# A change to a kernel

A Trainium2 kernel in raw Bass. Each change is traced through the code before it is run; then its result is given, and at the end why.

## The inputs

From the reference program:

~~~python
kernel_name = 'mk_gnn_preln_d4_gnn_r64_4ec2b2'
~~~

The reference program's inputs, by name, type and shape:

~~~text
x: float32 [100000, 32]
src: int32 [25000]
dst: int32 [25000]
edge_attr_16: float32 [25000, 16]
edge_attr_3: float32 [25000, 3]
L0_gnn_mu: float32 [32, 3]
L0_gnn_sigma: float32 [32, 3]
L0_gnn_W: float32 [32, 32]
L0_gnn_b: float32 [32]
L1_gnn_W1: float32 [64, 32, 32]
L1_gnn_R1: float32 [32, 32]
L1_gnn_b1: float32 [32]
L1_gnn_g1: float32 [32]
L1_gnn_be1: float32 [32]
L1_gnn_W2: float32 [64, 32, 32]
L1_gnn_R2: float32 [32, 32]
L1_gnn_b2: float32 [32]
L1_gnn_g2: float32 [32]
L1_gnn_be2: float32 [32]
L1_gnn_W3: float32 [64, 32, 32]
L1_gnn_R3: float32 [32, 32]
L1_gnn_b3: float32 [32]
L1_gnn_g3: float32 [32]
L1_gnn_be3: float32 [32]
L3_gnn_w1a: float32 [48, 96]
L3_gnn_b1a: float32 [96]
L3_gnn_w1b: float32 [96, 96]
L3_gnn_b1b: float32 [96]
L3_gnn_w2a: float32 [128, 48]
L3_gnn_b2a: float32 [48]
L3_gnn_w2b: float32 [48, 32]
L3_gnn_b2b: float32 [32]
~~~

## The kernel

This version passes the check below. Parts that the changes do not touch are left out, as marked.

~~~python
from contextlib import ExitStack
import concourse.bass as bass
from concourse import mybir
F32, BF16, I32 = mybir.dt.float32, mybir.dt.bfloat16, mybir.dt.int32
ACT, ALU, AX = mybir.ActivationFunctionType, mybir.AluOpType, mybir.AxisListType
N, F, E = 100000, 32, 25000
P, Q = 128, 4
BLOCKS = 50
EC = BLOCKS * P
EP = Q * EC
ROWS = EP // P
HR = ROWS // 2
FULL = E // P
REST = E - FULL * P
NB = N // Q // BLOCKS
NP = NB // 4
TW = F + 2
PADROW = N + Q * P
TN = N + Q * P + 32
SLOTS = TN * TW // 2
KS, K3 = 4, 64
DE, DH, DI = 16, 96, 48
LN_EPS = BN_EPS = 1e-5
SLOPE = 0.01
CH = 10
XP = 125
NT = N // XP // CH
BDS = ["W0", "R1", "R2", "R3"] + [f"w1x{j}" for j in range(3)] + [f"w1e{j}" for j in range(3)] \
    + [f"wcA{j}" for j in range(3)] + [f"wcB{j}" for j in range(3)] + ["w2aA", "w2aB", "w2bA", "w2bB"]
VECS = ["b0", "b1", "b2", "b3", "g1", "g2", "g3", "be1", "be2", "be3", "mu0", "mu1", "mu2", "sg0", "sg1", "sg2",
        "b2aA", "b2aB", "b2b", "bcA", "bcB", "eps", "a0", "c0", "a1", "c1", "a2", "c2", "a3", "c3"]
CONSTS = ["ident", "centre", "mean", "groups", "shift"]
def after(e, sem, n):
    if not isinstance(n, int) or n > 0:
        e.wait_ge(sem, n)
def each_block(e, step):
    for j in (1, 2):
        step(2 * j - 2, 0, j)
        step(2 * j - 1, 1, j)
    with e.Fori(3, BLOCKS // 2 + 1) as j:
        step(2 * j - 2, 0, j)
        step(2 * j - 1, 1, j)
def each_block_ahead(e, head, body):
    head(0, 0, 1)
    for j in (1, 2):
        head(2 * j - 1, 1, j)
        body(2 * j - 2, 0, j)
        head(2 * j, 0, j + 1)
        body(2 * j - 1, 1, j)
    with e.Fori(3, BLOCKS // 2) as j:
        head(2 * j - 1, 1, j)
        body(2 * j - 2, 0, j)
# ... lines 53 to 57 left out
def staged(e, *stages):
# ... lines 59 to 61 left out
        for lag, step in stages:
# ... lines 63 to 75 left out
def ln_centre(pe, s, n, t, i, g):
    after(pe, s["x" + n], i + 1)
    after(pe, s["h" + n], i)
    pe.matmul(t["cen"], g["centre"], t["x"], start=True, stop=True).then_inc(s["cen" + n], 1)
def ln_square(act, s, n, t, i):
    after(act, s["cen" + n], i + 1)
    act.activation(t["sq"], t["cen"], ACT.Square).then_inc(s["sq" + n], 1)
def ln_mean(pe, s, n, t, i, g):
    after(pe, s["sq" + n], i + 1)
    pe.matmul(t["var"], g["mean"], t["sq"], start=True, stop=True).then_inc(s["var" + n], 1)
def ln_root(act, s, n, t, i, g):
    after(act, s["var" + n], i + 1)
    act.activation(t["sd"], t["var"], ACT.Sqrt, bias=g["V"]["eps"]).then_inc(s["sd" + n], 1)
def bc(ap, n):
    return ap.unsqueeze(len(ap.shape)).broadcast_to(list(ap.shape) + [n])
# ... lines 91 to 96 left out
def sems(c, nc, phase, names):
    names = names.split()
    kept = {n: nc.alloc_semaphore(f"{phase}_{n}") for n in names if n[:3] == "got" or n[:4] == "sent"}
    s = {n: c.enter_context(nc.semaphore(f"{phase}_{n}")) for n in names if n not in kept}
    def zero():
        with nc.Block() as block:
            @block.gpsimd
            def _(e):
                for sem in s.values():
                    e.sem_clear(sem)
    c.callback(zero)
    return s | kept
def at(t, i, n=P):
    return t[:, bass.ds(i * n, n)]
def tiles(t, i):
    return t[:, :].rearrange("p (q b) -> p q b", q=Q)[:, :, bass.ds(i, 1)].rearrange("p q b -> p (q b)")
def copy(e, out, in_):
    return e.tensor_scalar(out, in_, 0.0, None, ALU.add)
LN = "x cen sq var sd rs h"
def ln_sems(n):
    return " ".join(a + n for a in LN.split())
def ln_tensor(pe, s, n, t, i, g):
    after(pe, s["x" + n], i + 1)
    after(pe, s["h" + n], i)
    pe.matmul(t["cen"], g["centre"], t["x"], start=True, stop=True).then_inc(s["cen" + n], 1)
    after(pe, s["sq" + n], i + 1)
    pe.matmul(t["var"], g["mean"], t["sq"], start=True, stop=True).then_inc(s["var" + n], 1)
def ln_scalar(act, s, n, t, i, g):
    after(act, s["cen" + n], i + 1)
    act.activation(t["sq"], t["cen"], ACT.Square).then_inc(s["sq" + n], 1)
    after(act, s["var" + n], i + 1)
    act.activation(t["sd"], t["var"], ACT.Sqrt, bias=g["V"]["eps"]).then_inc(s["sd" + n], 1)
# ... lines 129 to 133 left out
def stage_indices(e, s, st, k, j, table, i):
    e.tensor_copy(st[:, k, :], tiles(table, i)).then_inc(s[f"stg{k}"], 1)
    e.wait_ge(s[f"stg{k}"], 1)
    after(e, s[f"stg{k}"], j)
def gather(e, s, st, k, j, i, table, src, dst, used):
    after(e, used, i - 1)
    stage_indices(e, s, st, k, j, table, i)
    for q in range(Q):
        e.indirect_dma_start(dst[:, k, q, :], None, src, bass.IndirectOffsetOnAxis(ap=st[:, k, q:q + 1], axis=0)).then_inc(s[f"got{k}"], 16)
GATHER = "stg0 stg1 got0 got1"
def scan_phase(nc, g, tag, arrays):
    same, first, carry = g["same"], g["first"], g["carry"]
    n = len(arrays)
    with ExitStack() as c:
        s = sems(c, nc, tag, "scan x c copied")
# ... lines 149 to 170 left out
def setup(nc, g):
    a, V, BD, sb, psum = g["a"], g["V"], g["BD"], g["sb"], g["psum"]
    same, last, first, MSG, ident = g["same"], g["last"], g["first"], g["MSG"], g["ident"]
    srcflat, sameflat, lastflat = g["srcflat"], g["sameflat"], g["lastflat"]
    HS, HDW = g["HS"], g["HDW"][:, :, :, :].rearrange("p b w c -> p (b w c)")
    with ExitStack() as c:
        s = sems(c, nc, "in", "const clear zero idx idxw wts vec tails attr wide table pads xin0 xin1 xcp xout0 xout1 rowsf "
# ... lines 178 to 192 left out
        pt = psum(c, "pt", [P, 2, P])
# ... lines 194 to 389 left out
def degrees(nc, g):
    a, sb, psum, MSG, ident = g["a"], g["sb"], g["psum"], g["MSG"], g["ident"]
    scan_phase(nc, g, "cnt", [MSG])
    with ExitStack() as c:
        s = sems(c, nc, "deg", "fix eidx flat rows tr cnt pairs sd rd stg0 stg1 sent0 sent1")
        cr = sb(c, "cr", [HR, 2, P])
        pt = psum(c, "pt", [P, 2, P])
# ... lines 397 to 436 left out
            def step(i, k, j):
                after(e, s[f"sent{k}"], 64 * (j - 1))
                e.tensor_copy(pv[:, k], pairs[:, bass.ds(i, 1)].rearrange("p b q w -> p (b q) w")).then_inc(s[f"stg{k}"], 1)
                e.tensor_copy(st[:, k, :], tiles(g["slotI"], i)).then_inc(s[f"stg{k}"], 1)
                e.wait_ge(s[f"stg{k}"], 1)
                after(e, s[f"stg{k}"], 2 * j)
                for q in range(Q):
                    e.indirect_dma_start(slots, bass.IndirectOffsetOnAxis(ap=st[:, k, q:q + 1], axis=0), pv[:, k, q, :], None,
                                         bounds_check=SLOTS - 1, oob_is_err=False).then_inc(s[f"sent{k}"], 16)
# ... lines 446 to 448 left out
def layer0(nc, g):
    a, V, BD, sb, psum, ident = g["a"], g["V"], g["BD"], g["sb"], g["psum"], g["ident"]
    with ExitStack() as c:
        s = sems(c, nc, "l0", "const " + GATHER + " stf0 stf1 sts0 sts1 sent row0 row1 att0 att1 " + ln_sems("e")
                 + " xt gau g2 g3 ex m mw mwc sc eq cb ld ld2 ld3 addi sum av pad zi")
        xd = psum(c, "xd", [P, P])
# ... lines 455 to 457 left out
        gx, st, ss = sb(c, "gx", [P, 2, Q, F]), sb(c, "st", [P, 2, Q], I32), sb(c, "ss", [P, 2, Q], I32)
        x, sq, sd, h, m = (sb(c, n, [P, P]) for n in ("x", "sq", "sd", "h", "m"))
        att, gq, gs = sb(c, "att", [P, 2, P, 3]), sb(c, "gq", [P, 3, P]), sb(c, "gs", [P, P])
        row, S = sb(c, "row", [P, 2, Q * P]), sb(c, "S", [P, Q, Q * P])
        junk, sc, cb, ld = sb(c, "junk", [P, Q * P]), sb(c, "sc", [P, Q]), sb(c, "cb", [P, Q]), sb(c, "ld", [P, Q])
        mw, av, ai = sb(c, "mw", [P, Q, F]), sb(c, "av", [P, 2, Q, TW]), sb(c, "ai", [P, 2, Q], I32)
# ... lines 464 to 513 left out
        def _(e):
            def head(i, k, j):
                after(e, s[f"got{k}"], 64 * j)
                after(e, s["xe"], i)
                e.transpose(xd[:, :], gx[:, k, :, :], ident).then_inc(s["xt"], 1)
                ln_tensor(e, s, "e", t, i, g)
            def body(i, k, j):
# ... lines 521 to 531 left out
        def _(e):
            def head(i, k, j):
# ... lines 534 to 544 left out
            def body(i, k, j):
                after(e, s["mw"], i + 1)
                after(e, s["sum"], i)
                e.copy(mw[:, :, :], pw[:, :].rearrange("p (q f) -> p q f", q=Q)).then_inc(s["mwc"], 1)
                after(e, s["sum"], i + 1)
                after(e, s["sent"], 64 * (i - 1))
                e.wait_ge(s["pad"], 1)
                e.copy(av[:, k, :, 0:F], pe_[:, :, :]).then_inc(s["av"], 1)
            each_block_ahead(e, head, body)
        @block.vector
        def _(e):
            e.memset(av[:, :, :, :], 0.0).then_inc(s["pad"], 1)
            e.wait_ge(s["const"], 32)
            def head(i, k, j):
# ... lines 559 to 568 left out
            def body(i, k, j):
# ... lines 570 to 590 left out
def place(nc, g):
    V, sb, psum, ident, HS, HDW = g["V"], g["sb"], g["psum"], g["ident"], g["HS"], g["HDW"]
    with ExitStack() as c:
        s = sems(c, nc, "pl", GATHER + " stgd0 stgd1 tb0 tb1 xs0 xs1 xo0 xo1 yo0 yo1 et zt tc gc ptr hc " + ln_sems("e") + " " + ln_sems("z"))
        pxe, pxz = psum(c, "pxe", [P, 2, P]), psum(c, "pxz", [P, NB])
        cene, vare = psum(c, "cene", [P, 2 * P]), psum(c, "vare", [P, 2 * P])
        cenz, varz = psum(c, "cenz", [P, NB]), psum(c, "varz", [P, NB])
        gx, st = sb(c, "gx", [P, 2, 2, Q, TW]), sb(c, "st", [P, 2, 2, Q], I32)
        gc = sb(c, "gc", [P, 2, Q, F])
        tb, tc = sb(c, "tb", [NP, 2, Q, 4, TW]), sb(c, "tc", [NP, 4, Q, F])
        xe, sqe, sde, he = sb(c, "xe", [P, 2, 2 * P]), sb(c, "sqe", [P, 2 * P]), sb(c, "sde", [P, 2 * P]), sb(c, "he", [P, 2 * P])
        xz, sqz, sdz, hz = sb(c, "xz", [P, 2, NB]), sb(c, "sqz", [P, NB]), sb(c, "sdz", [P, NB]), sb(c, "hz", [P, 2, NB])
        tab = g["table"][0:N, :].rearrange("(q b p n) w -> b p q (n w)", q=Q, b=BLOCKS, p=NP)
        def te(k):
            return {"x": xe[:, k], "cen": cene[:, :], "sq": sqe[:, :], "var": vare[:, :], "sd": sde[:, :], "rs": sde[:, :], "h": he[:, :]}
# ... lines 606 to 670 left out
        def _(e):
            def step(i, k, j):
# ... lines 673 to 679 left out
                copy(e, tiles(g["cntS"], i), gx[:, k, 0, :, F + 1]).then_inc(s["ptr"], 1)
# ... lines 681 to 684 left out
                copy(e, HDW[:, bass.ds(i, 1)].rearrange("p b w c -> p (b w) c"), bc_first(he[:, P:2 * P], 2)).then_inc(s["hc"], 1)
            each_block(e, step)
    with ExitStack() as c:
        s = sems(c, nc, "ds", "m z sd r")
# ... lines 689 to 698 left out
            e.tensor_tensor(g["dinvS"][:, :], z[:, 0], z[:, 1], ALU.mult)
# ... lines 700 to 703 left out
def spline(nc, g, l):
    a, V, BD, sb, psum, ident = g["a"], g["V"], g["BD"], g["sb"], g["psum"], g["ident"]
    HS, MSG, basis = g["HS"], g["MSG"], g["basis"]
    with ExitStack() as c:
        s = sems(c, nc, f"sp{l}", "w " + GATHER + " yi0 yi1 yo0 yo1 ex ev lk ey hs hsd t1 t4 cf tt ttc y prod red m mw "
                 "zh zr zv zl zy st ag")
        px, pt = psum(c, "px", [P, P]), psum(c, "ptm", [P, P])
        ptt = psum(c, "ptt", [P, Q, P])
        py = [psum(c, f"py{n}", [P, 512]) for n in range(2)]
        pm, pz = psum(c, "pm", [P, P]), psum(c, "pz", [P, NB])
        Wl = sb(c, "Wl", [P, 16, F])
        gx, st = sb(c, "gx", [P, 2, Q, F]), sb(c, "st", [P, 2, Q], I32)
        v, lk, hs = sb(c, "v", [P, P]), sb(c, "lk", [P, P]), sb(c, "hs", [P, P])
# ... lines 717 to 726 left out
        def _(e):
# ... lines 728 to 730 left out
            def load(i, k, j):
                after(e, s["zy"], i - 1)
                e.dma_start(yz[:, k], g["yf"][bass.ds(i + (l - 1) * BLOCKS, 1)].rearrange("b p c -> (b p) c")).then_inc(s[f"yi{k}"], 16)
            def store(i, k, j):
                after(e, s["zy"], i + 1)
                e.dma_start(g["yf"][bass.ds(i + l * BLOCKS, 1)].rearrange("b p c -> (b p) c"), zv[:, k]).then_inc(s[f"yo{k}"], 16)
# ... lines 737 to 740 left out
        def _(e):
            e.wait_ge(s["w"], 64)
            def head(i, k, j):
                if l > 1:
# ... lines 745 to 747 left out
                    e.matmul(px[:, :], gx[:, k, :, :], ident, start=False, stop=True).then_inc(s["ex"], 1)
# ... lines 749 to 753 left out
                e.transpose(pt[:, :], hs[:, :], ident).then_inc(s["t1"], 1)
# ... lines 755 to 758 left out
            def body(i, k, j):
                after(e, s["ttc"], i + 1)
                for q in range(Q):
                    after(e, s["prod"], Q * i + q - 1)
                    e.matmul(py[q % 2][:, :], TT[:, k, q, :], Wl[:, :, :], start=True, stop=True).then_inc(s["y"], 1)
                after(e, s["red"], Q * (i + 1))
                after(e, s["mw"], i)
                e.transpose(pm[:, :], msg[:, :, :], ident).then_inc(s["m"], 1)
            each_block_ahead(e, head, body)
        @block.scalar
        def _(e):
            def head(i, k, j):
                after(e, s[f"yi{k}"], 16 * j)
                e.activation(yz[:, k], yz[:, k], ACT.Identity, bias=C, scale=A).then_inc(s["zh"], 1)
                if l > 1:
                    after(e, s["ex"], i + 1)
                    after(e, s["ey"], i)
                    e.activation(v[:, :], px[:, :], ACT.Identity, bias=V[f"b{l - 1}"]).then_inc(s["ev"], 1)
# ... lines 777 to 780 left out
                if l > 1:
# ... lines 782 to 784 left out
                    e.activation(hs[:, :], lk[:, :], ACT.Identity, bias=C, scale=A).then_inc(s["hs"], 1)
                after(e, s["tt"], i + 1)
                after(e, s["y"], Q * (i - 1))
                e.copy(TT[:, k], ptt[:, :, :]).then_inc(s["ttc"], 1)
            each_block(e, head)
        @block.vector
        def _(e):
            def head(i, k, j):
                if l > 1:
# ... lines 794 to 797 left out
                    e.tensor_tensor(lk[:, :], lk[:, :], at(HS, i), ALU.add).then_inc(s["ey"], 1)
                else:
                    after(e, s["t1"], i)
                    copy(e, hs[:, :], at(HS, i)).then_inc(s["hs"], 1)
                b0, b1, b2 = (basis[:, d].rearrange("p (q b) k -> p q b k", q=Q)[:, :, bass.ds(i, 1)].rearrange("p q b k -> p (q b) k") for d in range(3))
                after(e, s["prod"], Q * (i - 1))
                e.tensor_tensor(cf[:, k], bc(b1, KS), bc_mid(b0, KS), ALU.mult).then_inc(s["cf"], 1)
                if l > 1:
                    after(e, s["hs"], i + 1)
                    copy(e, at(HS, i), hs[:, :]).then_inc(s["hsd"], 1)
                after(e, s["t1"], i + 1)
                after(e, s["tt"], i)
                e.tensor_tensor(T4[:, :, :, :], bc_mid(pt[:, :].rearrange("p (q f) -> p q f", q=Q), KS), bc(b2, F), ALU.mult).then_inc(s["t4"], 1)
# ... lines 811 to 816 left out
                e.bn_stats(g["stats"][:, bass.ds(i, 1), :].rearrange("p b c -> p (b c)"), zv[:, k]).then_inc(s["st"], 1)
            def body(i, k, j):
                after(e, s["cf"], i + 1)
                after(e, s["m"], i)
                for q in range(Q):
# ... lines 822 to 824 left out
                    e.tensor_tensor(prod[:, q % 2], py[q % 2][:, :].rearrange("p (k f) -> p k f", f=F),
                                    bc(cf[:, k, q].rearrange("p a b -> p (a b)"), F), ALU.mult).then_inc(s["prod"], 1)
# ... lines 827 to 829 left out
                copy(e, at(MSG, i), pm[:, :]).then_inc(s["mw"], 1)
            each_block_ahead(e, head, body)
            e.wait_ge(s["st"], BLOCKS)
            e.bn_aggr(g["agg"][:, 0:2], g["stats"][:, :, :].rearrange("p b (t c) -> p (b t) c", c=3)).then_inc(s["ag"], 1)
def run_end(nc, g, l):
    V, BD, sb, psum, ident = g["V"], g["BD"], g["sb"], g["psum"], g["ident"]
    HDW, MSG, agg = g["HDW"], g["MSG"], g["agg"]
    with ExitStack() as c:
        s = sems(c, nc, f"re{l}", "mt t ag r0 r1 x v lk y ym st norm p q f n")
        pt, px, pg = psum(c, "pt", [P, 2, Q, F]), psum(c, "px", [P, 2, P]), psum(c, "pg", [P, 2])
        mt, ag = sb(c, "mt", [P, 2, P]), sb(c, "ag", [P, 2, Q, F])
        v, ym = sb(c, "v", [P, 2, 2, P]), sb(c, "ym", [P, 2, P])
        stats, sums = sb(c, "st2", [P, 2, BLOCKS, 6]), sb(c, "sums", [P, 2, 2])
        f = sb(c, "f", [P, 8])
        block = c.enter_context(nc.Block())
        def hdw(i):
            return HDW[:, bass.ds(i, 1)].rearrange("p b w c -> p (b w) c")
        @block.sync
        def _(e):
            def store(i, k, j):
                after(e, s["ag"], i + 1)
                e.dma_start(g["runs"][0:EP, :].rearrange("(q b p) f -> b p q f", q=Q, b=BLOCKS)[bass.ds(i, 1)].rearrange("b p q f -> (b p) q f"),
                            ag[:, k]).then_inc(s[f"r{k}"], 16)
            each_block(e, store)
            for k in range(2):
                e.wait_ge(s[f"r{k}"], 16 * (BLOCKS // 2))
        @block.tensor
        def _(e):
            def rows(i, k, j):
                after(e, s["mt"], i + 1)
                after(e, s["ag"], i - 1)
                e.transpose(pt[:, k].rearrange("p q f -> p (q f)"), mt[:, k, :], ident).then_inc(s["t"], 1)
            def states(i, k, j):
                after(e, s["ag"], i + 1)
                after(e, s["v"], i)
                e.matmul(px[:, :, :], BD[f"R{l}"], hdw(i), start=True, stop=False, skip_group_check=True)
                e.matmul(px[:, 0, :], ag[:, k, :, :], ident, start=False, stop=True, skip_group_check=True).then_inc(s["x"], 1)
            staged(e, (0, rows), (1, states))
            e.wait_ge(s["f"], 1)
            e.matmul(pg[:, :], g["groups"], f[:, 0:2], start=True, stop=True).then_inc(s["p"], 1)
        @block.scalar
        def _(e):
            def body(i, k, j):
                after(e, s["x"], i + 1)
                after(e, s["y"], i - 1)
                e.activation(v[:, k], px[:, :, :], ACT.Identity, bias=V[f"b{l}"]).then_inc(s["v"], 1)
            each_block(e, body)
# ... lines 877 to 879 left out
        def _(e):
            def carried(i, k, j):
                after(e, s["t"], i - 1)
                e.scalar_tensor_tensor(mt[:, k, :], at(g["first"], i), g["carry"][:, 0:1], at(MSG, i), ALU.mult, ALU.add).then_inc(s["mt"], 1)
            def means(i, k, j):
                after(e, s["t"], i + 1)
                after(e, s[f"r{k}"], 16 * (j - 1))
                after(e, s["x"], i - 1)
                e.tensor_tensor(ag[:, k], pt[:, k], bc(tiles(g["rcE"], i), F), ALU.mult).then_inc(s["ag"], 1)
            def leaky(i, k, j):
                after(e, s["v"], i + 1)
                if l < 3:
                    e.scalar_tensor_tensor(v[:, k], v[:, k], SLOPE, v[:, k], ALU.mult, ALU.max).then_inc(s["lk"], 1)
            def states(i, k, j):
                if l < 3:
                    after(e, s["lk"], i + 1)
                e.tensor_tensor(hdw(i), v[:, k], hdw(i), ALU.add).then_inc(s["y"], 1)
            def ends(i, k, j):
                after(e, s["y"], i + 1)
                after(e, s["st"], 2 * i)
                e.tensor_tensor(ym[:, :, :], hdw(i), bc_first(at(g["last"], i), 2), ALU.mult).then_inc(s["ym"], 1)
            def statistics(i, k, j):
                after(e, s["ym"], i + 1)
                for w in range(2):
                    e.bn_stats(stats[:, w, bass.ds(i, 1), :].rearrange("p b c -> p (b c)"), ym[:, w, :]).then_inc(s["st"], 1)
            staged(e, (3, leaky), (1, means), (3, states), (0, carried), (3, ends), (3, statistics))
            e.wait_ge(s["st"], 2 * BLOCKS)
            for w in range(2):
                e.bn_aggr(sums[:, w, :], stats[:, w].rearrange("p b (t c) -> p (b t) c", c=3)).then_inc(s["n"], 1)
            e.wait_ge(s["n"], 2)
            for w, (mean, var) in enumerate(((sums[:, 0, 0:1], sums[:, 0, 1:2]), (sums[:, 1, 0:1], sums[:, 1, 1:2]))):
                e.scalar_tensor_tensor(var, mean, mean, var, ALU.mult, ALU.add).then_inc(s["n"], 1)
            e.wait_ge(s["n"], 4)
            e.tensor_tensor(f[:, 2:4], sums[:, 0, :], sums[:, 1, :], ALU.subtract).then_inc(s["n"], 1)
# ... lines 914 to 920 left out
            e.tensor_scalar(f[:, 4:6], pg[:, :], 1.0 / N, None, ALU.mult).then_inc(s["q"], 1)
# ... lines 922 to 936 left out
            flat = HDW[:, :, :, :].rearrange("p b w c -> p (b w c)")
            e.tensor_scalar(flat, flat, V[f"a{l}"], V[f"c{l}"], ALU.mult, ALU.add).then_inc(s["norm"], 1)
def xsd_block(g, i):
    return g["xsd"][bass.ds(i, 1)].rearrange("b p c -> (b p) c")
# ... lines 941 to 947 stand in the diff
        v, hn, hm = sb(c, "v", [P, P]), sb(c, "hn", [P, P]), sb(c, "hm", [P, Q, F])
        x, sq, sd, h = sb(c, "x", [P, 2, 2 * P]), sb(c, "sq", [P, 2 * P]), sb(c, "sd", [P, 2 * P]), sb(c, "h", [P, 2 * P])
        xi = sb(c, "xi", [P, 2, 2 * P])
        def te(k):
            return {"x": x[:, k], "cen": cen[:, :], "sq": sq[:, :], "var": var[:, :], "sd": sd[:, :], "rs": sd[:, :], "h": h[:, :]}
        block = c.enter_context(nc.Block())
        @block.gpsimd
        def _(e):
            each_block(e, lambda i, k, j: gather(e, s, st, k, j, i, g["ptrI"], g["runs"], gx, s["ex"]))
# ... lines 957 to 1025 stand in the diff
        def _(e):
            def store(i, k, j):
                after(e, s["ag"], i + 1)
                e.dma_start(g["runs"][0:EP, :].rearrange("(q b p) f -> b p q f", q=Q, b=BLOCKS)[bass.ds(i, 1)].rearrange("b p q f -> (b p) q f"),
                            ag[:, k]).then_inc(s[f"r{k}"], 16)
            each_block(e, store)
            for k in range(2):
# ... lines 1033 to 1063 stand in the diff
        s = sems(c, nc, f"hg{n}", GATHER + " t hs hm m mw")
        pt, pm = psum(c, "pt", [P, P]), psum(c, "pm", [P, P])
        gx, st, hm = sb(c, "gx", [P, 2, Q, F]), sb(c, "st", [P, 2, Q], I32), sb(c, "hm", [P, Q, F])
        block = c.enter_context(nc.Block())
        @block.gpsimd
        def _(e):
            def step(i, k, j):
                after(e, s["hm"], i - 1)
                gather(e, s, st, k, j, i, g["ptrI"], g["runs"], gx, s["t"])
            each_block(e, step)
        @block.tensor
        def _(e):
            def step(i, k, j):
                after(e, s[f"got{k}"], 64 * j)
                after(e, s["hs"], i)
                e.transpose(pt[:, :], gx[:, k, :, :], ident).then_inc(s["t"], 1)
                after(e, s["hm"], i + 1)
                after(e, s["mw"], i)
                e.transpose(pm[:, :], hm[:, :, :], ident).then_inc(s["m"], 1)
            each_block(e, step)
        @block.vector
        def _(e):
            def step(i, k, j):
                after(e, s[f"got{k}"], 64 * j)
                after(e, s["m"], i)
                e.tensor_tensor(hm[:, :, :], gx[:, k], bc(tiles(g["dinvS"], i), F), ALU.mult).then_inc(s["hm"], 1)
                after(e, s["t"], i + 1)
                e.tensor_tensor(at(HS, i), pt[:, :], at(HS, i), ALU.add).then_inc(s["hs"], 1)
                after(e, s["m"], i + 1)
                copy(e, at(MSG, i), pm[:, :]).then_inc(s["mw"], 1)
            each_block(e, step)
def dense_end(nc, g):
    V, BD, sb, psum, ident = g["V"], g["BD"], g["sb"], g["psum"], g["ident"]
    with ExitStack() as c:
        s = sems(c, nc, "de", "yi0 yi1 xi0 xi1 oo0 oo1 y3 ab ga gb o ov o2 ot oc " + ln_sems("1") + " " + ln_sems("2"))
        cen1, var1, cen2, var2 = (psum(c, n, [P, NB]) for n in ("cen1", "var1", "cen2", "var2"))
        pa, pb, po = psum(c, "pa", [P, NB]), psum(c, "pb", [P, NB]), psum(c, "po", [P, NB])
        pt = psum(c, "pt", [NP, 4, P])
        y, xi, x = (g["MSG"][:, 2 * n * NB:2 * (n + 1) * NB].rearrange("p (k c) -> p k c", k=2) for n in range(3))
# ... lines 1103 to 1105 left out
        def t1(k):
# ... lines 1107 to 1112 left out
        def _(e):
            def load(i, k, j):
                after(e, s["x2"], i - 1)
                e.dma_start(y[:, k], g["yf"][bass.ds(i + 3 * BLOCKS, 1)].rearrange("b p c -> (b p) c")).then_inc(s[f"yi{k}"], 16)
                e.dma_start(xi[:, k], g["x0f"][bass.ds(i, 1)].rearrange("b p c -> (b p) c")).then_inc(s[f"xi{k}"], 16)
            def store(i, k, j):
                after(e, s["oc"], i + 1)
                e.dma_start(outv[bass.ds(i, 1)].rearrange("b p q w -> (b p) q w"), ot[:, k].rearrange("p q n f -> p q (n f)")).then_inc(s[f"oo{k}"], 16)
# ... lines 1121 to 1124 left out
        def _(e):
            def rows(i, k, j):
                after(e, s["o2"], i + 1)
                after(e, s["oc"], i)
                for n in range(4):
                    mm = e.transpose(pt[:, n, :], o[:, n * NP:(n + 1) * NP], ident)
                mm.then_inc(s["ot"], 1)
            def hidden(i, k, j):
                after(e, s["h2"], i + 1)
                after(e, s["gb"], i)
                e.matmul(pa[:, :], BD["w2aA"], sq2[:, :], start=True, stop=True)
                e.matmul(pb[:, :], BD["w2aB"], sq2[:, :], start=True, stop=True).then_inc(s["ab"], 1)
            def result(i, k, j):
                after(e, s["ga"], i + 1)
                after(e, s["gb"], i + 1)
                after(e, s["ov"], i)
                e.matmul(po[:, :], BD["w2bA"], ga[:, :], start=True, stop=False)
                e.matmul(po[:, :], BD["w2bB"], gb[:, :], start=False, stop=True).then_inc(s["o"], 1)
# ... lines 1143 to 1150 left out
        def _(e):
            def norm(i, k, j):
                after(e, s[f"yi{k}"], 16 * j)
                e.activation(y[:, k], y[:, k], ACT.Identity, bias=V["c3"], scale=V["a3"]).then_inc(s["y3"], 1)
# ... lines 1155 to 1160 left out
            def rows(i, k, j):
                after(e, s["ot"], i + 1)
                after(e, s[f"oo{k}"], 16 * (j - 1))
                e.copy(ot[:, k].rearrange("p q n f -> p n q f"), pt[:, :, :].rearrange("p n (q f) -> p n q f", q=Q)).then_inc(s["oc"], 1)
            def hidden(i, k, j):
                after(e, s["ab"], i + 1)
                after(e, s["o"], i)
                e.activation(ga[:, :], pa[:, :], ACT.Relu, bias=V["b2aA"]).then_inc(s["ga"], 1)
                e.activation(gb[:, :], pb[:, :], ACT.Relu, bias=V["b2aB"]).then_inc(s["gb"], 1)
            def result(i, k, j):
                after(e, s["o"], i + 1)
                after(e, s["ot"], i)
                e.activation(o[:, :], po[:, :], ACT.Identity, bias=V["b2b"]).then_inc(s["ov"], 1)
            staged(e, (0, norm),
                   (1, square1),
                   (4, rows),
                   (1, lambda i, k, j: ln_root(e, s, "1", t1(k), i, g)),
                   (3, hidden),
                   (2, square2),
                   (3, result),
                   (2, lambda i, k, j: ln_root(e, s, "2", t2(k), i, g)))
        @block.vector
        def _(e):
            def enter(i, k, j):
                after(e, s[f"xi{k}"], 16 * j)
                after(e, s["y3"], i + 1)
                e.tensor_tensor(y[:, k], xi[:, k], y[:, k], ALU.add).then_inc(s["x1"], 1)
            def hops(i, k, j):
                after(e, s["h1"], i + 1)
                after(e, s["o2"], i - 1)
                e.scalar_tensor_tensor(x[:, k], sq1[:, :], 0.25, y[:, k], ALU.mult, ALU.add).then_inc(s["x2"], 1)
            def result(i, k, j):
                after(e, s["ov"], i + 1)
                e.tensor_tensor(o[:, :], o[:, :], x[:, k], ALU.add).then_inc(s["o2"], 1)
            staged(e, (1, lambda i, k, j: ln_vector(e, s, "1", t1(k), i)),
                   (0, enter),
                   (3, result),
                   (1, hops),
                   (2, lambda i, k, j: ln_vector(e, s, "2", t2(k), i)))
# ... lines 1200 to 1206 stand in the diff
        gx, st = sb(c, "gx", [P, 2, Q, F]), sb(c, "st", [P, 2, Q], I32)
        hs, x, xi = sb(c, "hs", [P, P]), sb(c, "x", [P, 2, 2 * P]), sb(c, "xi", [P, 2, 2 * P])
        sq, sd, h = sb(c, "sq", [P, 2 * P]), sb(c, "sd", [P, 2 * P]), sb(c, "h", [P, 2 * P])
        atr, atf, h1 = sb(c, "atr", [P, 2, Q, F]), sb(c, "atf", [P, P]), sb(c, "h1", [P, 3, P])
        def te(k):
            return {"x": x[:, k], "cen": cen[:, :], "sq": sq[:, :], "var": var[:, :], "sd": sd[:, :], "rs": sd[:, :], "h": h[:, :]}
        block = c.enter_context(nc.Block())
        @block.gpsimd
        def _(e):
            each_block(e, lambda i, k, j: gather(e, s, st, k, j, i, g["ptrI"], g["runs"], gx, s["t"]))
        @block.sync
# ... lines 1218 to 1246 stand in the diff
                for n in range(3):
# ... lines 1248 to 1294 stand in the diff
        s = sems(c, nc, "nm", "bias xi0 xi1 mt t ag p g0 o ov o2 ot oc stg0 stg1 sent0 sent1")
        pt, ph = psum(c, "pt", [P, 2, P]), psum(c, "ph", [P, 2, P])
        po, pr = psum(c, "po", [P, P]), psum(c, "pr", [P, P])
        mt, ag, x = sb(c, "mt", [P, 2, P]), sb(c, "ag", [P, 2, Q, F]), sb(c, "x", [P, 2, 2 * P])
# ... lines 1299 to 1302 left out
        def _(e):
            def load(i, k, j):
                after(e, s["o2"], i - 1)
                e.dma_start(x[:, k], xsd_block(g, i)).then_inc(s[f"xi{k}"], 16)
            each_block(e, load)
        @block.gpsimd
        def _(e):
            def step(i, k, j):
                after(e, s["oc"], i + 1)
                after(e, s[f"sent{k}"], 64 * (j - 1))
                stage_indices(e, s, st, k, j, g["outI"], i)
                for q in range(Q):
                    e.indirect_dma_start(g["out"], bass.IndirectOffsetOnAxis(ap=st[:, k, q:q + 1], axis=0), ot[:, k, q, :], None,
                                         bounds_check=N - 1, oob_is_err=False).then_inc(s[f"sent{k}"], 16)
            each_block(e, step)
            for k in range(2):
# ... lines 1319 to 1330 stand in the diff
                for w, name in enumerate(("w2aA", "w2aB")):
# ... lines 1332 to 1379 stand in the diff
        def dram(name, shape, dt=F32):
            return nc.dram_tensor(name, shape, dt, kind="Internal").ap()
        used = {}
        def unique(name):
# ... lines 1384 to 1387 left out
        def psum(c, name, shape):
            return c.enter_context(nc.psum_tensor(unique(name), shape, F32))
# ... lines 1390 to 1400 left out
        g["HS"], g["MSG"] = sb(top, "HS", [P, EC]), sb(top, "MSG", [P, EC])
        g["HDW"] = sb(top, "HDW", [P, BLOCKS, 2, P])
        g["basis"] = sb(top, "basis", [P, 3, ROWS, KS])
        for n in ("srcE", "dstE", "lastE", "cntE", "cntS", "rcE", "dinvD", "dinvS"):
# ... lines 1405 to 1460 left out
~~~

## The check

Each version is built for the chip and then run in the instruction-level simulator with its race detector on. The run must end, and the outputs must be finite and agree with the reference within bounds. A version can fail by a data race, a semaphore race, a deadlock, NaN or inf, wrong values, a read of memory that it has not written, or a refusal by the build. The simulator fills memory that was never written with NaN and refuses most reads of bytes that still belong to an earlier tile. The race detector takes semaphore waits and drains, with what follows from them, as order. Queue order serves between TensorE's matmuls and transposes, except in the row-tile case below; on another engine it does not order a compute instruction's write after an earlier compute instruction's read, whatever the distance. It also counts as data races, when nothing orders them, two engines on one PSUM bank and 32-partition quadrant, reads included; two matmuls from different row tiles of one tiling mode into one bank and quadrant; and two Pool instructions in which different Q7 cores both read or both write the same 16 partitions, the cores being counted from each operand's start partition. A wait on an engine's compute instruction covers its earlier compute instructions. Most reads of SBUF or PSUM bytes last written under another tensor's name are refused, padding included.

## Change 1, to the kernel above

~~~diff
--- before.py
+++ after.py
@@ -941,7 +941,7 @@
 def hops_start(nc, g):
     V, BD, sb, psum, ident, HS, HDW, MSG = g["V"], g["BD"], g["sb"], g["psum"], g["ident"], g["HS"], g["HDW"], g["MSG"]
     with ExitStack() as c:
-        s = sems(c, nc, "hp", GATHER + " xi0 xi1 xo0 xo1 ex ev ey hn xd hc hd t1 hm m mw " + ln_sems("e"))
+        s = sems(c, nc, "hp", GATHER + " xi0 xi1 xo0 xo1 ex ev ey hn hc t1 hm m mw " + ln_sems("e"))
         px, pt, pm = psum(c, "px", [P, P]), psum(c, "pt", [P, P]), psum(c, "pm", [P, P])
         cen, var = psum(c, "cen", [P, 2 * P]), psum(c, "var", [P, 2 * P])
         gx, st = sb(c, "gx", [P, 2, Q, F]), sb(c, "st", [P, 2, Q], I32)
@@ -957,69 +957,81 @@
         @block.sync
         def _(e):
             def load(i, k, j):
-                after(e, s["xe"], 2 * (i - 1))
+                after(e, s["xe"], i - 1)
                 e.dma_start(xi[:, k], xsd_block(g, i)).then_inc(s[f"xi{k}"], 16)
             def store(i, k, j):
-                after(e, s["xe"], 2 * (i + 1))
-                after(e, s["cene"], i + 1)
+                after(e, s["xe"], i + 1)
                 e.dma_start(xsd_block(g, i), x[:, k]).then_inc(s[f"xo{k}"], 16)
             each_block_ahead(e, load, store)
             for k in range(2):
                 e.wait_ge(s[f"xo{k}"], 16 * (BLOCKS // 2))
         @block.tensor
         def _(e):
-            def step(i, k, j):
+            def sources(i, k, j):
                 after(e, s[f"got{k}"], 64 * j)
                 after(e, s["ev"], i)
                 e.matmul(px[:, :], BD["R3"], at(HS, i), start=True, stop=False)
                 e.matmul(px[:, :], gx[:, k, :, :], ident, start=False, stop=True).then_inc(s["ex"], 1)
-                after(e, s["xe"], 2 * (i + 1))
-                ln_tensor(e, s, "e", te(k), i, g)
+            def rows(i, k, j):
                 after(e, s["he"], i + 1)
                 after(e, s["hm"], i)
                 e.transpose(pt[:, :], h[:, 0:P], ident).then_inc(s["t1"], 1)
+            def messages(i, k, j):
                 after(e, s["hm"], i + 1)
                 after(e, s["mw"], i)
                 e.transpose(pm[:, :], hm[:, :, :], ident).then_inc(s["m"], 1)
-            each_block(e, step)
+            staged(e, (1, lambda i, k, j: ln_centre(e, s, "e", te(k), i, g)),
+                   (0, sources),
+                   (2, rows),
+                   (1, lambda i, k, j: ln_mean(e, s, "e", te(k), i, g)),
+                   (2, messages))
         @block.scalar
         def _(e):
-            def step(i, k, j):
+            def layer(i, k, j):
                 after(e, s["ex"], i + 1)
                 after(e, s["ey"], i)
                 e.activation(v[:, :], px[:, :], ACT.Identity, bias=V["b3"]).then_inc(s["ev"], 1)
+            def norm(i, k, j):
                 after(e, s["ey"], i + 1)
+                after(e, s["xe"], i)
                 e.activation(hn[:, :], v[:, :], ACT.Identity, bias=V["c3"], scale=V["a3"]).then_inc(s["hn"], 1)
-                ln_scalar(e, s, "e", te(k), i, g)
-            each_block(e, step)
+            staged(e, (1, lambda i, k, j: ln_square(e, s, "e", te(k), i)),
+                   (0, layer),
+                   (0, norm),
+                   (1, lambda i, k, j: ln_root(e, s, "e", te(k), i, g)))
         @block.vector
         def _(e):
-            def step(i, k, j):
-                after(e, s[f"xi{k}"], 16 * j)
-                after(e, s[f"xo{k}"], 16 * (j - 1))
-                e.tensor_tensor(x[:, k, P:2 * P], xi[:, k, P:2 * P], HDW[:, bass.ds(i, 1), 0, :].rearrange("p b c -> p (b c)"), ALU.add).then_inc(s["xe"], 1)
+            def layer(i, k, j):
                 after(e, s["ev"], i + 1)
                 after(e, s["hn"], i)
                 e.tensor_tensor(v[:, :], v[:, :], at(HS, i), ALU.add).then_inc(s["ey"], 1)
+            def messages(i, k, j):
+                after(e, s["t1"], i + 1)
+                after(e, s["m"], i)
+                e.tensor_tensor(hm[:, :, :], pt[:, :].rearrange("p (q f) -> p q f", q=Q), bc(tiles(g["dinvS"], i), F), ALU.mult).then_inc(s["hm"], 1)
+            def residual(i, k, j):
+                after(e, s[f"xi{k}"], 16 * j)
+                after(e, s[f"xo{k}"], 16 * (j - 1))
+                e.tensor_tensor(x[:, k, P:2 * P], xi[:, k, P:2 * P], HDW[:, bass.ds(i, 1), 0, :].rearrange("p b c -> p (b c)"), ALU.add)
                 after(e, s["hn"], i + 1)
                 e.tensor_tensor(x[:, k, 0:P], xi[:, k, 0:P], hn[:, :], ALU.add).then_inc(s["xe"], 1)
+            def states(i, k, j):
                 after(e, s["t1"], i)
                 after(e, s["hc"], i)
                 ln_vector(e, s, "e", te(k), i)
+            def keep(i, k, j):
                 after(e, s["he"], i + 1)
                 copy(e, at(HS, i), h[:, 0:P])
                 copy(e, HDW[:, bass.ds(i, 1), 0, :].rearrange("p b c -> p (b c)"), h[:, P:2 * P]).then_inc(s["hc"], 1)
-                after(e, s["t1"], i + 1)
-                after(e, s["m"], i)
-                e.tensor_tensor(hm[:, :, :], pt[:, :].rearrange("p (q f) -> p q f", q=Q), bc(tiles(g["dinvS"], i), F), ALU.mult).then_inc(s["hm"], 1)
+            def write(i, k, j):
                 after(e, s["m"], i + 1)
                 copy(e, at(MSG, i), pm[:, :]).then_inc(s["mw"], 1)
-            each_block(e, step)
+            staged(e, (3, write), (0, layer), (2, messages), (0, residual), (1, states), (1, keep))
 def hop_end(nc, g, n):
     sb, psum, ident, HDW, MSG = g["sb"], g["psum"], g["ident"], g["HDW"], g["MSG"]
     with ExitStack() as c:
         s = sems(c, nc, f"he{n}", "mt t ag r0 r1 x y")
-        pt, px = psum(c, "pt", [P, Q, F]), psum(c, "px", [P, P])
+        pt, px = psum(c, "pt", [P, 2, Q, F]), psum(c, "px", [P, 2, P])
         mt, ag = sb(c, "mt", [P, 2, P]), sb(c, "ag", [P, 2, Q, F])
         block = c.enter_context(nc.Block())
         @block.sync
@@ -1033,31 +1045,30 @@
                 e.wait_ge(s[f"r{k}"], 16 * (BLOCKS // 2))
         @block.tensor
         def _(e):
-            def head(i, k, j):
+            def rows(i, k, j):
                 after(e, s["mt"], i + 1)
-                after(e, s["ag"], i)
-                e.transpose(pt[:, :, :].rearrange("p q f -> p (q f)"), mt[:, k], ident).then_inc(s["t"], 1)
-            def body(i, k, j):
+                after(e, s["ag"], i - 1)
+                e.transpose(pt[:, k].rearrange("p q f -> p (q f)"), mt[:, k], ident).then_inc(s["t"], 1)
+            def states(i, k, j):
                 after(e, s["ag"], i + 1)
-                after(e, s["y"], i)
-                e.transpose(px[:, :], ag[:, k, :, :], ident).then_inc(s["x"], 1)
-            each_block_ahead(e, head, body)
+                after(e, s["y"], i - 1)
+                e.transpose(px[:, k], ag[:, k, :, :], ident).then_inc(s["x"], 1)
+            staged(e, (0, rows), (1, states))
         @block.vector
         def _(e):
-            def mt_block(i, k):
+            def carried(i, k, j):
                 after(e, s["t"], i - 1)
                 e.scalar_tensor_tensor(mt[:, k], at(g["first"], i), g["carry"][:, 0:1], at(MSG, i), ALU.mult, ALU.add).then_inc(s["mt"], 1)
-            def head(i, k, j):
-                mt_block(i, k)
+            def sums(i, k, j):
                 after(e, s["t"], i + 1)
                 after(e, s[f"r{k}"], 16 * (j - 1))
                 after(e, s["x"], i - 1)
-                e.tensor_tensor(ag[:, k], pt[:, :, :], bc(tiles(g["dinvD"], i), F), ALU.mult).then_inc(s["ag"], 1)
-            def body(i, k, j):
+                e.tensor_tensor(ag[:, k], pt[:, k], bc(tiles(g["dinvD"], i), F), ALU.mult).then_inc(s["ag"], 1)
+            def states(i, k, j):
                 after(e, s["x"], i + 1)
                 d = HDW[:, bass.ds(i, 1), 0, :].rearrange("p b c -> p (b c)")
-                e.tensor_tensor(d, px[:, :], d, ALU.add).then_inc(s["y"], 1)
-            each_block_ahead(e, head, body)
+                e.tensor_tensor(d, px[:, k], d, ALU.add).then_inc(s["y"], 1)
+            staged(e, (0, carried), (1, sums), (3, states))
 def hop_gather(nc, g, n):
     sb, psum, ident, HS, MSG = g["sb"], g["psum"], g["ident"], g["HS"], g["MSG"]
     with ExitStack() as c:
@@ -1200,7 +1211,7 @@
 def edge_mlp(nc, g):
     V, BD, sb, psum, ident, HS, HDW, MSG = g["V"], g["BD"], g["sb"], g["psum"], g["ident"], g["HS"], g["HDW"], g["MSG"]
     with ExitStack() as c:
-        s = sems(c, nc, "em", GATHER + " xi0 xi1 xo0 xo1 at0 at1 pad t hs xd hc att atc j h1 m mw " + ln_sems("e"))
+        s = sems(c, nc, "em", GATHER + " xi0 xi1 xo0 xo1 at0 at1 pad t hs hc att atc j h1 m mw " + ln_sems("e"))
         px, pat = psum(c, "px", [P, P]), psum(c, "pat", [P, P])
         cen, var = psum(c, "cen", [P, 2 * P]), psum(c, "var", [P, 2 * P])
         pj, pm = psum(c, "pj", [P, 3, P]), psum(c, "pm", [P, 2, P])
@@ -1218,29 +1229,28 @@
         def _(e):
             e.wait_ge(s["pad"], 2)
             def load(i, k, j):
-                after(e, s["xe"], 2 * (i - 1))
+                after(e, s["xe"], i - 1)
                 e.dma_start(xi[:, k], xsd_block(g, i)).then_inc(s[f"xi{k}"], 16)
                 after(e, s["att"], i - 1)
                 e.dma_start(atr[:, k, :, 0:DE], g["attr16"].rearrange("(q b p) d -> b p q d", q=Q, b=BLOCKS)[bass.ds(i, 1)]
                             .rearrange("b p q d -> (b p) q d")).then_inc(s[f"at{k}"], 16)
             def store(i, k, j):
-                after(e, s["xe"], 2 * (i + 1))
-                after(e, s["cene"], i + 1)
+                after(e, s["xe"], i + 1)
                 e.dma_start(xsd_block(g, i), x[:, k]).then_inc(s[f"xo{k}"], 16)
             each_block_ahead(e, load, store)
             for k in range(2):
                 e.wait_ge(s[f"xo{k}"], 16 * (BLOCKS // 2))
         @block.tensor
         def _(e):
-            def step(i, k, j):
+            def sources(i, k, j):
+                after(e, s[f"got{k}"], 64 * j)
+                after(e, s["hs"], i)
+                e.transpose(px[:, :], gx[:, k, :, :], ident).then_inc(s["t"], 1)
+            def attributes(i, k, j):
                 after(e, s[f"at{k}"], 16 * j)
                 after(e, s["atc"], i)
                 e.transpose(pat[:, :], atr[:, k, :, :], ident).then_inc(s["att"], 1)
-                after(e, s[f"got{k}"], 64 * j)
-                after(e, s["hs"], i)
-                e.transpose(px[:, :], gx[:, k, :, :], ident).then_inc(s["t"], 1)
-                after(e, s["xe"], 2 * (i + 1))
-                ln_tensor(e, s, "e", te(k), i, g)
+            def hidden(i, k, j):
                 after(e, s["he"], i + 1)
                 after(e, s["atc"], i + 1)
                 after(e, s["h1"], i)
@@ -1248,47 +1258,62 @@
                     e.matmul(pj[:, n, :], BD[f"w1x{n}"], h[:, 0:P], start=True, stop=False)
                     mm = e.matmul(pj[:, n, :], BD[f"w1e{n}"], atf[:, :], start=False, stop=True)
                 mm.then_inc(s["j"], 1)
+            def messages(i, k, j):
                 after(e, s["h1"], i + 1)
                 after(e, s["mw"], i)
                 for w, name in enumerate(("wcA", "wcB")):
                     for n in range(3):
                         mm = e.matmul(pm[:, w, :], BD[f"{name}{n}"], h1[:, n, :], start=(n == 0), stop=(n == 2))
                 mm.then_inc(s["m"], 1)
-            each_block(e, step)
+            staged(e, (1, lambda i, k, j: ln_centre(e, s, "e", te(k), i, g)),
+                   (0, sources),
+                   (2, hidden),
+                   (1, attributes),
+                   (1, lambda i, k, j: ln_mean(e, s, "e", te(k), i, g)),
+                   (2, messages))
         @block.scalar
         def _(e):
-            def step(i, k, j):
+            def attributes(i, k, j):
                 after(e, s["att"], i + 1)
                 after(e, s["j"], i)
                 e.copy(atf[:, :], pat[:, :]).then_inc(s["atc"], 1)
-                ln_scalar(e, s, "e", te(k), i, g)
+            def hidden(i, k, j):
                 after(e, s["j"], i + 1)
                 after(e, s["m"], i)
                 e.activation(h1[:, :, :], pj[:, :, :], ACT.Relu).then_inc(s["h1"], 1)
-            each_block(e, step)
+            staged(e, (1, lambda i, k, j: ln_square(e, s, "e", te(k), i)),
+                   (2, hidden),
+                   (1, attributes),
+                   (1, lambda i, k, j: ln_root(e, s, "e", te(k), i, g)))
         @block.vector
         def _(e):
             e.memset(atr[:, :, :, :], 0.0).then_inc(s["pad"], 1)
             e.wait_ge(s["pad"], 1)
             e.memset(atr[:, :, :, DE:DE + 1], 1.0).then_inc(s["pad"], 1)
-            def step(i, k, j):
-                d = HDW[:, bass.ds(i, 1), 0, :].rearrange("p b c -> p (b c)")
+            def d(i):
+                return HDW[:, bass.ds(i, 1), 0, :].rearrange("p b c -> p (b c)")
+            def sources(i, k, j):
+                after(e, s["t"], i + 1)
+                after(e, s["xe"], i)
+                e.tensor_tensor(hs[:, :], px[:, :], at(HS, i), ALU.add).then_inc(s["hs"], 1)
+            def residual(i, k, j):
                 after(e, s[f"xi{k}"], 16 * j)
                 after(e, s[f"xo{k}"], 16 * (j - 1))
-                e.scalar_tensor_tensor(x[:, k, P:2 * P], d, 0.25, xi[:, k, P:2 * P], ALU.mult, ALU.add).then_inc(s["xe"], 1)
-                after(e, s["t"], i + 1)
-                e.tensor_tensor(hs[:, :], px[:, :], at(HS, i), ALU.add).then_inc(s["hs"], 1)
+                e.scalar_tensor_tensor(x[:, k, P:2 * P], d(i), 0.25, xi[:, k, P:2 * P], ALU.mult, ALU.add)
                 after(e, s["hs"], i + 1)
                 e.scalar_tensor_tensor(x[:, k, 0:P], hs[:, :], 0.25, xi[:, k, 0:P], ALU.mult, ALU.add).then_inc(s["xe"], 1)
+            def states(i, k, j):
                 after(e, s["j"], i)
                 after(e, s["hc"], i)
                 ln_vector(e, s, "e", te(k), i)
+            def keep(i, k, j):
                 after(e, s["he"], i + 1)
-                copy(e, d, h[:, P:2 * P]).then_inc(s["hc"], 1)
+                copy(e, d(i), h[:, P:2 * P]).then_inc(s["hc"], 1)
+            def write(i, k, j):
                 after(e, s["m"], i + 1)
                 copy(e, at(MSG, i), pm[:, 0, :])
                 copy(e, at(HS, i), pm[:, 1, :]).then_inc(s["mw"], 1)
-            each_block(e, step)
+            staged(e, (3, write), (0, sources), (0, residual), (1, states), (1, keep))
 def node_mlp(nc, g):
     V, BD, sb, psum, ident, HDW = g["V"], g["BD"], g["sb"], g["psum"], g["ident"], g["HDW"]
     with ExitStack() as c:
@@ -1319,12 +1344,13 @@
                 e.wait_ge(s[f"sent{k}"], 64 * (BLOCKS // 2))
         @block.tensor
         def _(e):
-            def step(i, k, j):
+            def means(i, k, j):
                 after(e, s["mt"], 2 * (i + 1))
                 after(e, s["ag"], i)
                 for w in range(2):
                     mm = e.transpose(pt[:, w, :], mt[:, w, :], ident)
                 mm.then_inc(s["t"], 1)
+            def hidden(i, k, j):
                 after(e, s["ag"], i + 1)
                 after(e, s["g0"], 2 * i)
                 d = HDW[:, bass.ds(i, 1), 0, :].rearrange("p b c -> p (b c)")
@@ -1332,48 +1358,54 @@
                     e.matmul(ph[:, w, :], BD[name], d, start=True, stop=False)
                     mm = e.matmul(ph[:, w, :], ag[:, w, :, :], ident, start=False, stop=True)
                 mm.then_inc(s["p"], 1)
+            def result(i, k, j):
                 after(e, s["g0"], 2 * (i + 1))
                 after(e, s["ov"], i)
                 e.matmul(po[:, :], BD["w2bA"], gh[:, 0, :], start=True, stop=False)
                 e.matmul(po[:, :], BD["w2bB"], gh[:, 1, :], start=False, stop=True).then_inc(s["o"], 1)
+            def rows(i, k, j):
                 after(e, s["o2"], i + 1)
                 after(e, s["oc"], i)
                 e.transpose(pr[:, :], o2[:, :], ident).then_inc(s["ot"], 1)
-            each_block(e, step)
+            staged(e, (1, hidden), (0, means), (2, rows), (1, result))
         @block.scalar
         def _(e):
             e.wait_ge(s["bias"], 2)
-            def step(i, k, j):
+            def hidden(i, k, j):
                 after(e, s["p"], i + 1)
                 after(e, s["o"], i)
                 for w in range(2):
                     e.activation(gh[:, w, :], ph[:, w, :], ACT.Relu, bias=bias[:, w:w + 1]).then_inc(s["g0"], 1)
+            def result(i, k, j):
                 after(e, s["o"], i + 1)
                 after(e, s["o2"], i)
                 e.activation(o[:, :], po[:, :], ACT.Identity, bias=V["b2b"]).then_inc(s["ov"], 1)
+            def rows(i, k, j):
                 after(e, s["ot"], i + 1)
                 after(e, s[f"sent{k}"], 64 * (j - 1))
                 e.copy(ot[:, k], pr[:, :].rearrange("p (q f) -> p q f", q=Q)).then_inc(s["oc"], 1)
-            each_block(e, step)
+            staged(e, (1, hidden), (2, rows), (1, result))
         @block.vector
         def _(e):
             e.tensor_tensor(bias[:, 0:1], V["b2aA"], V["bcA"], ALU.add).then_inc(s["bias"], 1)
             e.tensor_tensor(bias[:, 1:2], V["b2aB"], V["bcB"], ALU.add).then_inc(s["bias"], 1)
-            def step(i, k, j):
+            def carried(i, k, j):
                 after(e, s["t"], i)
                 for w, m in enumerate((g["MSG"], g["HS"])):
                     e.scalar_tensor_tensor(mt[:, w, :], at(g["first"], i), g["carry"][:, w:w + 1], at(m, i), ALU.mult, ALU.add).then_inc(s["mt"], 1)
+            def means(i, k, j):
                 after(e, s["t"], i + 1)
                 after(e, s["p"], i)
                 r = tiles(g["rcE"], i)
                 for w in range(2):
                     ins = e.tensor_tensor(ag[:, w], pt[:, w, :].rearrange("p (q f) -> p q f", q=Q), bc(r, F), ALU.mult)
                 ins.then_inc(s["ag"], 1)
+            def result(i, k, j):
                 after(e, s["ov"], i + 1)
                 after(e, s[f"xi{k}"], 16 * j)
                 after(e, s["ot"], i)
                 e.tensor_tensor(o2[:, :], o[:, :], x[:, k, P:2 * P], ALU.add).then_inc(s["o2"], 1)
-            each_block(e, step)
+            staged(e, (0, carried), (0, means), (1, result))
 def build(nc, a, out):
     top = ExitStack()
     with top:
~~~

### Trace

1. The hunks, in order.
- hops_start: semaphores `xd`, `hd` dropped; `xe` now counts once per block; sync waits rescaled and the `cene` wait in `store` removed; PE, ACT and DVE steps split into `staged` stages; `norm` gains `after(xe, i)`.
- hop_end: `pt` becomes [P,2,Q,F] and `px` becomes [P,2,P], both indexed by `k`; PE waits relaxed to `ag >= i-1` and `y >= i-1`; staged orders.
- edge_mlp: `xd` dropped; the same `xe` recount; staged orders; `sources` on DVE gains `after(xe, i)`.
- node_mlp: steps split into stages; waits unchanged.

2. The body of `staged` is left out. Its printed line `for lag, step in stages` and its uses suggest that at tick t each stage runs for block t-lag, in list order. The steps below use that reading.

3. hop_end, PSUM geometry. `pt` holds 2×4×32×4 B = 1024 B per partition, and `px` holds 2×128×4 B = 1024 B. The Trainium skill, "PSUM — Partial Sum Buffer", gives a bank as 2 KiB and says a different address in the same bank and quadrant still collides. So `pt[:,0]` and `pt[:,1]` share a bank if the tensor starts on a bank boundary. The same holds for `px`. All accesses cover 128 partitions. The allocator's placement is not printed.

4. hop_end, `pt`. PE writes it in `rows(i)` after `mt >= i+1` and `ag >= i-1`. DVE reads it in `sums(i)` after `t >= i+1`, then increments `ag`.
- The DVE tick order is carried(t), sums(t-1), states(t-3).
- rows(1) needs `mt >= 2`, and `after(ag, 0)` emits no wait. carried(1) meets it at DVE tick 1.
- The next DVE instruction is sums(0), which needs only `t >= 1` and reads `pt[:,0]`.
- Does anything order rows(1) against sums(0)? PE tick 1 runs rows(1) before states(0), so the `ag >= 1` wait of states(0) comes too late. sums(0) waits on `t >= 1` only, which rows(0) meets. Its `r0` and `x` waits have counts 0 and -1 and are dropped.
- The PE write of `pt[:,1]` and the DVE read of `pt[:,0]` are therefore unordered, in one bank.
- Middle trip: rows(25) is released by carried(25) and `ag >= 24`, which covers sums(23). PE's earlier states(23) also needs only `ag >= 24`. sums(24) follows carried(25) and waits `t >= 25` and `x >= 23`. The pair is unordered again.

5. The passing run_end has the same `pt` shape and the same `after(e, s["ag"], i - 1)`, so the difference must be found.
- Its DVE order puts `(1, means)` before `(0, carried)`. means(t-1) precedes carried(t) on the queue.
- rows(t) waits `mt >= t+1`, and a wait on carried(t) covers the earlier means(t-1). The read of the other half is finished before PE writes.
- means(t) waits `t >= t+1`, which orders the other direction.
- In hop_end the list is `(0, carried), (1, sums)`, which reverses that order and removes the cover. The careful ordering in run_end agrees with both halves lying in one bank. The conflict of step 4 stands.

6. hop_end, `px`. PE states(i) waits `ag >= i+1` and `y >= i-1`. DVE states(i) reads `px[:,k]` at tick i+3.
- PE states(1) writes `px[:,1]` after sums(1), which runs at DVE tick 2, with no `y` wait.
- DVE states(0) runs at tick 3 after sums(2). sums(2) waits `x >= 1`, which covers PE states(0) only.
- PE states(1) and DVE states(0) are unordered in one bank, a second conflict.
- Deadlock check: PE states(i) needs DVE states(i-2) at tick i+1, which follows sums(i). sums(i) needs rows(i) at PE tick i, and carried(i+1) needs rows(i-1). No cycle forms.

7. hops_start, counts. `xe` increments once per block, on the second write of `residual`. `ln_centre` waits `xe >= i+1`, which covers both halves of `x[:,k]`.
- `load(i)` waits `xe >= i-1`, so residual(i-2) has read `xi[:,k]`.
- `store(i)` only reads `x`, so the removed `cene` wait guarded no write by the store itself.
- Is `x[:,k]` rewritten in residual(i+2) before centre(i) has read it? states(i) runs at DVE tick i+1, and `ln_vector` is left out, though it consumes `cen`. PE order also helps: residual(i+2) waits `hn`, which follows `ex` of sources(i+2), issued on PE after centre(i). That chain closes it.

8. hops_start, buffers.
- `v`: ACT layer(i) waits `ey >= i`. Its write follows the read by norm(i-1) on the same engine. Besides `got{k}`, sources(i) waits only `ev >= i`, so the order comes from elsewhere. PE tick i runs centre(i-1) first, which waits `xe >= i`, and residual(i-1) waited `hn >= i`. Ordered.
- `hn`: the new `after(xe, i)` guards the rewrite.
- `sq`: square(i) waits `cen >= i+1`. centre(i) waited `he >= i`, which lies after mean(i-1).
- `h`: states(i) waits `t1 >= i` and `hc >= i`. rows(i-1) runs at PE tick i+1, after centre(i) and sources(i+1), and needs `hm >= i-1` from DVE tick i. Reachable.
- `HS` block i: keep(i) writes after `he >= i+1`, downstream of sources(i) and layer(i).
- Progress: messages(t-2) on PE needs `mw >= t-2`, from write(t-3) first in DVE tick t, which needs PE tick t-1. mean(t-1) needs square(t-1), first in ACT tick t. No cycle appears.

9. edge_mlp.
- `hs` is guarded by the new `after(xe, i)`.
- hidden(t-2) on PE needs `he >= t-1` from DVE tick t-1 and `atc >= t-1` from ACT tick t-1.
- ACT attributes(t-1) needs `j >= t-1` and `att >= t`, both issued in PE tick t before mean(t-1). root follows it.
- DVE states(t-1) needs `j >= t-1` from PE tick t, which is reachable.
- keep(i) overwrites `d(i)` after `he`, downstream of residual(i).
- write(i) overwrites `HS` block i long after sources(i), chained through `m`.
- `pm` and `pj` have one reader each, guarded by `mw` and `h1`. No fault is seen.

10. node_mlp. Buffers are single and the waits are unchanged.
- PE tick t runs hidden(t-1), which needs `ag >= t` from DVE tick t-1, then means(t), which needs carried(t).
- rows(t-2) needs `o2 >= t-1` from DVE tick t-1.
- ACT result(t-1) needs `o2 >= t-1`. DVE result(t-1) needs `ot >= t-1`, from rows(t-2) in PE tick t.
- `x[:,k]` loads wait `o2 >= i-1`. This function closes.

11. Weighing. No new operand is illegal, and PSUM growth stays inside one bank per tensor. hops_start shows no fault on the printed lines. The first fault expected is in the first hop_end: the transpose into `pt[:,1]` against the DVE read of `pt[:,0]`, unordered on every schedule from block 1. The `px` conflict follows. The forecast is a data race by PSUM bank conflict, resting on the reading of `staged` and on both halves sharing a bank.

Verdict before the run: it fails with a data race (chance of passing: 10 in 100).

### Result

The version failed with a data race.

~~~text
PsumBankConflict: PSUM bank conflict (core 0): DVE READ(pt_8) and the earlier PE WRITE(pt_8) both use PSUM bank 0, partitions 0-31, and nothing orders them: the earlier instruction is PE instruction #4737 and engine DVE is only synchronized with PE instructions through #4736.
Prior Instruction I-9332 :  PE Matmult wait:S[he1_mt]>=2 out=[dt.float32@pt_8_set+128:[[256, 128], [1, 128]]] in=[dt.float32@consts_set:[[640, 128], [1, 128]], dt.float32@mt_4_set+128:[[256, 128], [1, 128]]] start_tensor_calc=True stop_tensor_calc=True is_transpose=True tile_size=(128, 128) tile_position=(0, 0)  update:S[he1_t]++1
Current Instruction I-9399 : DVE TensorTensor wait:S[he1_t]>=1 out=[dt.float32@ag_4_set:[[256, 128], [1, 128]]] in=[dt.float32@pt_8_set:[[256, 128], [1, 128]], dt.float32@dinvD_set:[[200, 128], [50, 4], [0, 32]]] op=AluOpType.mult  update:S[he1_ag]++1
~~~

## Trying a fix

Step 4 found it, and step 5 the missing cover: I-9332 is rows(1), released by he1_mt>=2, and I-9399 is sums(0), on he1_t>=1, both on pt_8 in bank 0. DVE knows PE through #4736, not #4737. Step 6's px pair is mended too.

~~~diff
--- before.py
+++ after.py
@@ -1052,5 +1052,5 @@
             def states(i, k, j):
                 after(e, s["ag"], i + 1)
-                after(e, s["y"], i - 1)
+                after(e, s["y"], i)
                 e.transpose(px[:, k], ag[:, k, :, :], ident).then_inc(s["x"], 1)
             staged(e, (0, rows), (1, states))
@@ -1069,5 +1069,5 @@
                 d = HDW[:, bass.ds(i, 1), 0, :].rearrange("p b c -> p (b c)")
                 e.tensor_tensor(d, px[:, k], d, ALU.add).then_inc(s["y"], 1)
-            staged(e, (0, carried), (1, sums), (3, states))
+            staged(e, (1, sums), (3, states), (0, carried))
 def hop_gather(nc, g, n):
     sb, psum, ident, HS, MSG = g["sb"], g["psum"], g["ident"], g["HS"], g["MSG"]
~~~

The `mt` wait of rows(i) now covers sums(i-1), and `y >= i` puts the read by DVE states(i-1) before PE states(i). That read comes at DVE tick i+2 and needs rows(i+1), which PE issues before states(i), so no cycle appears. This rests on the likely reading of `staged`. The remaining risk is a hidden fault in the later edge_mlp or node_mlp, whose printed waits recount clean. Chance of passing: 86 in 100.

The patched version passed the check.

The run confirms that hop_end passes with both edits and that no second fault shows in the simulator; the patched version was not run on a chip. It does not test either edit alone. The patch cures the fault. It gives up PE and DVE overlap on the two halves of `pt` and `px`, which a shared bank forbids anyway, and puts back the old `y` wait. Order `(2, states), (1, sums), (0, carried)` with `y >= i - 1` would likely serve too.

## Why change 1 failed

The rule comes from the Trainium skill, "PSUM — Partial Sum Buffer": two engines on one bank and quadrant collide even at disjoint columns. A chip would be harmed whenever the two overlap, with status 1004 and mostly wrong reads.

Before the change, `after(e, s["ag"], i)` in `head` and `after(e, s["y"], i)` in `body` held each PE write until DVE had read the previous block.

The trace in hindsight. The forecast was right. Steps 3 to 5 decided it, naming the reported pair.

Step 4, "states(23) also needs only `ag >= 24`": it also waits `y >= 22`, which does not cover sums(24) either.

Step 7, "That chain closes it": the `hn` wait precedes only the write of `x[:, k, 0:P]`. The earlier write of `x[:, k, P:2 * P]` is covered by `ev >= i + 3` in layer(i+2).

Step 10, "Buffers are single": `x`, `ot` and `st` are indexed by `k` and have two halves.

Step 2 guessed the left-out `staged`, step 3 the placement, and steps 7 to 9 leaned on `ln_vector`. The message fits the guessed order and settles the shared bank for `pt`. The `px` conflict of step 6 was mended together with the first, so no run reported it. The patched version keeps the hunks of hops_start, edge_mlp and node_mlp as changed, and they passed together with it.

To carry over. When a PSUM tensor is double-buffered by an index `k` and the producer's wait is relaxed by one block, compute whether both halves fall in one 2 KiB bank. If they do, and the accesses share a 32-partition quadrant, check that a wait orders the TensorE write of one half against the other engine's read of the other half.
